# A change to a kernel

A Trainium2 kernel in raw Bass. Each change is traced through the code before it is run; then its result is given, and at the end why.

## The inputs

The reference program's inputs, by name, type and shape:

~~~text
L0_attn_x: float32 [16, 256, 128]
L0_attn_W_theta: float32 [32, 128]
L0_attn_W_phi: float32 [32, 128]
L0_attn_W_g: float32 [128, 128]
L0_ffn_w1_w: float32 [512, 128]
L0_ffn_w1_s: float32 [512]
L0_ffn_w2_w: float32 [512, 128]
L0_ffn_w2_s: float32 [512]
L0_ffn_h1_w: float32 [512, 512]
L0_ffn_h1_s: float32 [512]
L0_ffn_h2_w: float32 [512, 512]
L0_ffn_h2_s: float32 [512]
L0_ffn_w3_w: float32 [128, 512]
L0_ffn_w3_s: float32 [128]
L1_attn_W_Q: float32 [128, 128]
L1_attn_W_K: float32 [128, 128]
L1_attn_W_V: float32 [128, 128]
L1_attn_W_O: float32 [128, 128]
L1_ffn_Wr: float32 [8, 128]
L1_ffn_A: float32 [8, 64, 128]
L1_ffn_Bw: float32 [8, 128, 64]
~~~

## The kernel

This version passes the check below. Parts that the changes do not touch are left out, as marked.

~~~python
from contextlib import ExitStack
from dataclasses import dataclass, field
import numpy as np
import concourse.bass as bass
from concourse import mybir
F32 = mybir.dt.float32
F32R = mybir.dt.float32r
BF16 = mybir.dt.bfloat16
ALU = mybir.AluOpType
ACT = mybir.ActivationFunctionType
AX = mybir.AxisListType.X
NB = 16
S = 256
D = 128
HID = 512
NC = 8
TC = 512
NH = 16
# ... lines 19 to 24 left out
class Step:
# ... lines 26 to 38 left out
    emptied: list = field(default_factory=list)
    emptied2: list = field(default_factory=list)
    given: object = None
    src: object = None
    at: dict = field(default_factory=dict)
    done: float = 0.0
# ... lines 45 to 51 stand in the diff
    "up": [("P", 0.92, 1.07)], "silu": [("A", 0.57, 0.68)], "mul": [("V", 0.66, 0.75)],
    "split": [("A", 0.49, 0.6), ("V", 0.6, 0.69)], "hid": [("P", 0.92, 1.07)], "gelu": [("A", 0.69, 0.66)],
    "down": [("P", 0.92, 1.07)], "y": [("A", 0.57, 0.67)], "back": [("P", 0.37, 0.6), ("V", 0.6, 0.68)],
    "theta": [("P", 0.98, 1.05), ("A", 0.48, 0.57)], "phi": [("P", 0.44, 0.71), ("A", 0.32, 0.43)],
    "pg": [("P", 0.99, 1.06), ("A", 0.26, 0.36)], "att0": [("P", 1.08, 1.15), ("V", 0.6, 0.68)],
    "table": [("P", 1.1, 1.3), ("V", 0.6, 0.68)], "logit": [("P", 0.37, 0.55), ("V", 0.85, 0.95)],
    "tanh": [("A", 0.09, 0.2)], "gate": [("V", 0.14, 0.23)], "pick": [("G", 2.75, 2.82)], "pick_b": [("G", 1.25, 1.3)],
    "expert": [("P", 0.42, 0.6), ("V", 0.33, 0.41)],
# ... lines 60 to 74 stand in the diff
KINDS = {"up": "r", "hid": "r", "down": "r", "pass1": "h", "pass2": "h"}
# ... lines 76 to 83 stand in the diff
    def __init__(self, ids):
        self.ids, self.i = list(ids), -1
        self.free = {k: [] for k in self.ids}
    def get(self, order):
        while True:
            for k in range(len(self.ids)):
                i = self.ids[(self.i + 1 + k) % len(self.ids)]
                free = self.free[i]
                if free is not None and order.left(free) <= order.clock["P"] + AHEAD:
                    self.i = self.ids.index(i)
                    self.free[i] = None
                    return i, free
            yield
class Order:
    def __init__(self):
        self.steps, self.count = [], {}
# ... lines 100 to 102 left out
        self.sr = Ring((6, 7))
# ... lines 104 to 109 left out
        self.bank = [[] for _ in range(6)]
        self.jobs = []
        self.l0_done = set()
        self.queue = list(QUEUE)
        self.ups = 0
        self.last_down = {}
        self.dead = []
        self.first = None
        self.turn = {"prep": 0, "reloc": 0, "peaks": 0, "probs": 0}
# ... lines 119 to 124 stand in the diff
        self.outs = [0] * NC
        self.table = self.pe = ""
        self.idle_from = 0.0
        self.lay()
    def put(self, name, **k):
        n = self.count.get(name, 0)
        self.count[name] = n + 1
        st = Step(name, n, **k)
        self.steps.append(st)
        src = list(st.src) if isinstance(st.src, (list, tuple)) else [st.src]
        if name in ("hid", "down"):
            src = src[st.x:st.x + 2]
        ready = max([s.at["A"] if s.name in ("cast0", "cast1") else s.done for s in src if s is not None]
# ... lines 138 to 144 stand in the diff
            if eng == "P":
                kind = KINDS.get(name, "f")
                self.clock["P"] += 0.08 * (kind != "h" and self.pe == "h")
                self.pe = kind
            if eng == "A":
                table = "gelu" if name == "tanh" and self.table == "silu" else TABLES.get(name, self.table)
                self.clock["A"] += 1.29 * (table != self.table)
                self.table = table
            if i or name == "up":
                t = max(t, later - 0.45 * (name == "up"))
            s0 = max((ready if name in BESIDE else t) + HOPS[eng], self.clock[eng])
            if eng == "P":
                self.fill(s0)
                self.idle_from = s0 + us
            self.note(eng, s0, s0 + us, name)
            self.clock[eng] = s0 + us
            t = st.at[eng] = s0 + way[0]
        st.done = max([t] + [st.at[e] for e in st.at if name in BESIDE])
        return st
    def fill(self, t):
        free = {b: f for b, f in [*enumerate(self.bank), *self.sr.free.items()] if f}
# ... lines 166 to 179 left out
    def add(self, prio, job):
        self.jobs.append((prio, len(self.steps), job))
# ... lines 182 to 193 left out
    def until(self, t):
        while self.clock["P"] + AHEAD < t:
            yield
# ... lines 197 to 211 left out
        i, free = yield from self.lnr.get(self)
        st = self.put("stat", kind=kind, c=c, i=i, emptied=free, src=src)
        yield from self.until(st.done - 0.5)
        st = self.put("power", kind=kind, c=c, i=i, src=st)
# ... lines 216 to 223 left out
        while p and c not in self.l0_done:
            yield
        i, nm = yield from self.layer_norm("f", c, None)
        b, free = yield from self.sr.get(self)
        xt = self.put("xtf", c=c, s=s, i=i, b=b, emptied=free, src=nm)
        self.lnr.free[i] = [xt]
        self.sr.free[b] = [xt]
# ... lines 231 to 303 left out
        _, free = yield from self.yr.get(self)
        y = self.put("y", c=c, b=b, src=mm, emptied=free)
        self.bank[b] = [y]
        yield from self.until(y.done)
        b, free = yield from self.sr.get(self)
        bk = self.put("back", c=c, b=b, emptied=free, src=y)
        self.sr.free[b] = [bk]
        self.yr.free[0] = [bk]
# ... lines 312 to 316 left out
        b, free = yield from self.sr.get(self)
        xt = self.put("xta", c=c, i=i, x=x, b=b, emptied=free, emptied2=xfree, src=nm)
        self.lnr.free[i] = [xt]
        self.sr.free[b] = [xt]
        yield from self.until(xt.done)
        return x, xt
    def attn0(self, c, src):
        sr = self.sr
        x, xt = yield from self.normed_T("a", c, src)
        q, qfree = yield from self.l0r.get(self)
        b, free = yield from sr.get(self)
        th = self.put("theta", c=c, x=x, b=b, emptied=free, emptied2=qfree, src=xt)
        sr.free[b] = [th]
# ... lines 330 to 333 left out
        self.xtr.free[x] = [ph]
        yield from self.until(ph.done)
        b, free = yield from sr.get(self)
        mm = self.put("pg", c=c, b=b, emptied=free, emptied2=qfree, src=ph)
        sr.free[b] = [mm]
        yield from self.until(mm.done)
        b, free = yield from sr.get(self)
        o = self.put("att0", c=c, b=b, emptied=free, src=(mm, th))
        self.l0r.free[q] = [o]
        sr.free[b] = [o]
# ... lines 344 to 348 left out
        b, free = yield from self.sr.get(self)
        lg = self.put("logit", c=c, x=x, i=n, b=b, emptied=free, emptied2=nfree, src=xt)
        self.sr.free[b] = [lg]
# ... lines 352 to 364 left out
        self.xtr.free[x] = self.moer.free[n] = out
# ... lines 366 to 369 left out
    def prepare(self, c, src):
        sr = self.sr
# ... lines 372 to 376 left out
        b, free = yield from sr.get(self)
        xt = self.put("xtp", c=c, i=i, x=x, b=b, emptied=free, emptied2=xfree, src=nm)
        self.lnr.free[i] = [xt]
        sr.free[b] = [xt]
# ... lines 381 to 383 left out
        for side in (1, 0):
# ... lines 385 to 392 left out
            for cast, rest in (("cast0", "rest0"), ("cast1", "rest1")):
                yield from self.until(a.done - 0.3)
                a = self.put(cast, c=c, g=side, src=a)
                a = self.put(rest, c=c, g=side, src=a)
        self.rope.free[0] = []
        b, free = yield from sr.get(self)
        va = self.put("value", c=c, x=x, b=b, emptied=free)
        sr.free[b] = [va]
        self.xpr.free[x] = [va]
        for h in range(2):
            self.add(6, self.attend(2 * c + h, a, va))
    def opening(self):
        for n in range(KEPT):
            m = 1 if n < 3 else 2
            while len(self.dead) < m:
# ... lines 408 to 414 stand in the diff
        yield from self.until(max(self.left(self.qfree[u % KEPT]), prep.done - 0.5))
        rl = self.put("reloc", u=u, c=u // 2, emptied=self.qfree[u % KEPT], src=prep)
        self.qfree[u % KEPT] = None
        self.turn["reloc"] += 1
        self.add(self.lead, self.peaks(u, rl))
        while self.vfree[u % KEPT] is None:
            yield
        yield from self.until(self.left(self.vfree[u % KEPT]))
# ... lines 423 to 429 stand in the diff
        yield from self.until(rl.done)
        for i in range(8):
            k = yield from self.pair("V")
            p1 = self.put("pass1", u=u, g=i, src=rl, b=k, emptied=self.bank[k] + self.bank[k + 1])
# ... lines 434 to 440 stand in the diff
        yield from self.until(pk.done)
        b, free = yield from self.sr.get(self)
        mx = self.put("max_out", u=u, b=b, emptied=free, src=pk)
        self.hmfree = [mx]
        self.sr.free[b] = [mx]
        yield from self.until(mx.done)
        self.add(6, self.probs(u, mx))
    def probs(self, u, mx):
        while self.turn["probs"] != u or len(self.dead) < 2:
            yield
        ps = []
        for i in range(8):
            if i > 3 and i % 2 == 0:
                yield from self.until(ps[i - 3].done)
                yield from self.weigh(u, i // 2 - 2)
            while self.pbfree[i % 4] is None:
                yield
            k = yield from self.pair("A")
            p2 = self.put("pass2", u=u, g=i, b=k, src=mx, emptied=self.bank[k] + self.bank[k + 1],
                          emptied2=self.pbfree[i % 4])
            self.pbfree[i % 4] = None
            self.bank[k] = self.bank[k + 1] = [p2]
            ps.append(p2)
            if i < 7:
                yield
        self.qfree[u % KEPT] = [p2]
        self.turn["probs"] += 1
        for g in (2, 3):
# ... lines 469 to 475 stand in the diff
        self.sr.free[b] = [w]
        self.pbfree[2 * g % 4] = self.pbfree[2 * g % 4 + 1] = [w]
# ... lines 478 to 499 stand in the diff
        self.vcfree[u % 2] = [o]
        self.sr.free[b] = [o]
        self.outs[u // 2] += 1
        if self.outs[u // 2] == 2:
            o = yield from self.moe(u // 2, o, "n")
            yield from self.until(o.done)
            self.put("store", c=u // 2)
    def lay(self):
        self.put("weights", j=0)
        self.add(3, self.stream(0))
        self.add(3, self.stream(1))
        self.add(4, self.opening())
        self.run()
class Once:
    def __init__(self, e, seen=None):
        self.e, self.seen = e, dict(seen or {})
    def wait_ge(self, sem, n):
        if n > 0 and self.seen.get(id(sem), 0) < n:
            self.e.wait_ge(sem, n)
            self.seen[id(sem)] = n
def build(nc, I, out):
    order = Order()
    with ExitStack() as ctx:
        def sb(name, shape, dt=F32):
            return ctx.enter_context(nc.sbuf_tensor(name, shape, dt))
        def sem(name):
            return ctx.enter_context(nc.semaphore(name))
        X = sb("X", [128, 32, D])
        IDN = sb("IDN", [128, 128])
# ... lines 529 to 586 left out
        G = staged(first, "G", [128, 3, TC])
        WH = staged(first, "WH", [128, 5632], F32R)
        WL = staged(first, "WL", [128, 5632], F32R)
        first.close()
        QS, KS, VA = {}, {}, {}
        for n in range(KEPT):
            QS[n] = sb(f"QS{n}", [128, 8, S], BF16)
            KS[n] = sb(f"KS{n}", [128, 8, S], BF16)
            VA[n] = sb(f"VA{n}", [128, 2, NH, 32])
# ... lines 596 to 615 stand in the diff
        p_value, p_max, p_pass1, p_pass2, p_weigh = (
            sem(n) for n in ("p_value", "p_max", "p_pass1", "p_pass2", "p_weigh"))
        p_proj, p_flag = sem("p_proj"), sem("p_flag")
        a_xh, a_silu, a_gelu, a_hi, a_y, a_wh = (sem(n) for n in ("a_xh", "a_silu", "a_gelu", "a_hi", "a_y", "a_wh"))
        a_xn, a_xt, a_theta, a_phi, a_pg, a_tanh = (
            sem(n) for n in ("a_xn", "a_xt", "a_theta", "a_phi", "a_pg", "a_tanh"))
        a_xp, a_value, a_vexp, a_prob, a_ot, a_scan, a_cast = (
            sem(n) for n in ("a_xp", "a_value", "a_vexp", "a_prob", "a_ot", "a_scan", "a_cast"))
        v_stat, v_nr, v_xn, v_xl, v_h, v_lo, v_x = (
            sem(n) for n in ("v_stat", "v_nr", "v_xn", "v_xl", "v_h", "v_lo", "v_x"))
# ... lines 626 to 633 stand in the diff
        n_dk = 6 * 16
        def bank(i):
            return PSA[:, i, :]
        def chunk(c):
            return X[:, 4 * c:4 * c + 4, :].rearrange("p a d -> p (a d)")
        def cut(t, k):
            return t[:, TC * k:TC * k + TC]
        nth_down, k = {}, 0
        for st in order.steps:
# ... lines 643 to 646 left out
        for st in order.steps:
            ages[id(st)] = x_age.get(st.c, 0)
            if st.name in ("back", "att0", "expert", "proj"):
                k += 1
                x_age[st.c] = nth_x[id(st)] = k
        def emptied(w, steps):
            for st in steps:
# ... lines 654 to 685 left out
                    w.wait_ge(a_value, m)
                elif st.name == "max_out":
                    w.wait_ge(v_mt, m)
                elif st.name == "pass1":
                    w.wait_ge(v_mx, m)
                elif st.name == "pass2":
# ... lines 692 to 699 stand in the diff
            if part == 0:
                w.wait_ge(v_wh, 1)
            else:
                w.wait_ge(a_wh, part)
        def ffns_dead(w, n):
            for st in order.dead[:n]:
                w.wait_ge(p_down, nth_down[id(st)])
        def tensor(e, w, steps, lo):
# ... lines 708 to 713 left out
            for st in steps:
                n, c, b, u, g = st.n, st.c, st.b, st.u, st.g
                if st.name in ("xtf", "xta", "xtp"):
                    if st.src.name == "norm_a":
                        w.wait_ge(a_xn, st.src.n + 1)
                    else:
                        w.wait_ge(v_xn, st.src.n + 1)
                        w.wait_ge(g_xn, st.src.n + 1)
                    w.wait_ge(s_w[0], 32)
# ... lines 723 to 726 left out
                elif st.name == "up":
# ... lines 728 to 731 left out
                    term(bank(b), 128 * j, XH[st.s][:, :], XL[st.s][:, :], 0, True, True).then_inc(p_up, 1)
                    emptied(w, st.emptied2)
                    term(bank(st.b2), 512 + 128 * j, XH[st.s][:, :], XL[st.s][:, :], 0, True, True).then_inc(p_up, 1)
# ... lines 735 to 758 left out
                elif st.name == "flag":
                    w.wait_ge(v_sec, 2)
                    w.wait_ge(g_c, 1)
                    emptied(w, st.emptied)
                    e.matmul(PSA[0:1, b, 0:1], FL[:, 0:1], FS[:, 3:4], start=True, stop=True).then_inc(p_flag, 1)
                elif st.name == "theta":
                    w.wait_ge(a_xt, st.src.n + 1)
                    w.wait_ge(s_w[4], n_w4)
                    emptied(w, st.emptied)
                    e.matmul(PSA[0:32, b, :], TH[:, :], XT[:, st.x, :], start=True, stop=True).then_inc(p_theta, 1)
# ... lines 769 to 792 left out
                elif st.name == "logit":
                    w.wait_ge(a_xt, st.src.n + 1)
                    w.wait_ge(s_w[4], n_w4)
# ... lines 796 to 801 left out
                elif st.name == "table":
                    w.wait_ge(s_w[4], n_w4)
# ... lines 804 to 808 left out
                elif st.name == "expert":
                    w.wait_ge(g_wb, 4 * st.src.n + 2 * st.h + 2)
# ... lines 811 to 816 left out
                elif st.name == "qk":
                    w.wait_ge(a_xp, st.src.n + 1)
                    w.wait_ge(s_w[4], n_w4)
                    emptied(w, st.emptied)
                    e.matmul(bank(b), WQ[:, g, :], XP[:, st.x, :], start=True, stop=True).then_inc(p_qk, 1)
# ... lines 822 to 827 left out
                elif st.name == "pass1":
                    K, Q = KS[u % KEPT], QS[u % KEPT]
                    w.wait_ge(s_qs[u % KEPT], 64 * (u // KEPT + 1))
                    w.wait_ge(g_c, 4)
# ... lines 832 to 844 left out
                elif st.name == "keep":
                    w.wait_ge(g_c, 4)
# ... lines 847 to 849 left out
                elif st.name == "max_out":
                    w.wait_ge(v_peak, 3 * st.src.n + 3)
                    emptied(w, st.emptied)
                    T = PSA[0:32, b, 0:128].bitcast(BF16)
# ... lines 854 to 857 left out
                elif st.name == "pass2":
# ... lines 859 to 861 left out
                    for k in range(2):
                        for h in range(2):
                            o = PSA[:, b + h, 0:384].rearrange("p (t q) -> p t q", t=3)
# ... lines 865 to 869 left out
                elif st.name == "weigh":
                    V = VA[u % KEPT]
                    w.wait_ge(g_sel, 8 * u + 2 * g + 2)
                    w.wait_ge(a_vexp, u + 1)
                    emptied(w, st.emptied)
                    for k in range(2):
                        for v in range(4):
                            P = PB[:, (2 * g + v // 2) % 4, :, v % 2, :]
# ... lines 878 to 897 stand in the diff
                                     start=True, stop=True)
                    t.then_inc(p_proj, 1)
        def vector(e, w):
            for st in order.steps:
                n, c, b, i, u, g = st.n, st.c, st.b, st.i, st.u, st.g
                if st.name == "stat":
# ... lines 904 to 915 left out
                    e.tensor_scalar(VE[:, i, :], MV[:, i, :, 1], EPS, None, ALU.add).then_inc(v_stat, 1)
                elif st.name == "scaled":
                    w.wait_ge(g_rs, st.src.n + 1)
                    e.scalar_tensor_tensor(out=NR[:, i, :], in0=MV[:, i, :, 0], scalar=-1.0, in1=RS[:, i, :],
                                           op0=ALU.mult, op1=ALU.mult).then_inc(v_nr, 1)
                elif st.name == "norm":
                    w.wait_ge(g_rs, st.src.n + 1)
# ... lines 923 to 926 left out
                elif st.name == "xtf":
                    w.wait_ge(a_xh, n + 1)
                    e.tensor_tensor(XL[st.s][:, :], bank(b), XH[st.s][:, :], ALU.subtract).then_inc(v_xl, 1)
                elif st.name == "mul":
                    w.wait_ge(p_up, 2 * n + 2)
                    w.wait_ge(a_silu, n + 1)
                    w.wait_ge(s_w[0], 32)
                    e.scalar_tensor_tensor(out=G[:, i, :], in0=bank(b), scalar=SC[:, 4 + st.j:5 + st.j],
                                           in1=G[:, i, :], op0=ALU.mult, op1=ALU.mult).then_inc(v_h, 1)
# ... lines 936 to 940 left out
                elif st.name == "back":
                    w.wait_ge(p_back, n + 1)
                    w.wait_ge(v_x, ages[id(st)])
                    e.scalar_tensor_tensor(out=chunk(c), in0=bank(b), scalar=0.5, in1=chunk(c), op0=ALU.mult,
                                           op1=ALU.add).then_inc(v_x, 1)
                elif st.name == "expert":
# ... lines 947 to 949 left out
                    e.tensor_tensor(half, PSA[:, b, 0:256], half, ALU.add).then_inc(v_x, 1)
                elif st.name == "att0":
                    w.wait_ge(p_att0, n + 1)
                    w.wait_ge(v_x, ages[id(st)])
                    e.tensor_tensor(chunk(c), bank(b), chunk(c), ALU.add).then_inc(v_x, 1)
                elif st.name == "proj":
                    w.wait_ge(p_proj, n + 1)
                    w.wait_ge(v_x, ages[id(st)])
                    half = X[:, 2 * u:2 * u + 2, :].rearrange("p a d -> p (a d)")
                    e.tensor_tensor(half, PSA[:, b, 0:256], half, ALU.add).then_inc(v_x, 1)
                elif st.name == "weights":
                    a, z = PARTS[st.j]
                    w.wait_ge(s_w[1 + st.j], 16)
# ... lines 963 to 971 left out
                elif st.name == "flag":
                    w.wait_ge(p_flag, 1)
                    e.tensor_copy(FI[:, :], PSA[0:1, b, 0:1]).then_inc(v_flag, 1)
                elif st.name == "table":
                    w.wait_ge(p_table, n + 1)
                    e.tensor_tensor(PT[:, st.x::2, :], PSA[:, b, :].rearrange("p (k d) -> p k d", k=4),
                                    IDN[:, :].rearrange("p (o d) -> p o d", o=1).to_broadcast([128, 4, 128]),
                                    ALU.add).then_inc(v_table, 1)
                elif st.name == "logit":
# ... lines 981 to 983 left out
                    for h in range(2):
                        e.max(TOP[:, i, h, :], PSA[:, b, 8 * h:8 * h + 8]).then_inc(v_top, 1)
                    for h in range(2):
                        w.wait_ge(v_top, 2 * n + h + 1)
                        e.max_index(WHO[:, i, h, :], TOP[:, i, h, :], PSA[:, b, 8 * h:8 * h + 8]).then_inc(v_who, 1)
# ... lines 989 to 991 left out
                elif st.name == "gate":
                    w.wait_ge(a_tanh, st.src.n + 1)
                    e.tensor_scalar(GS[:, i, :, 0], TT[:, i, :], 0.25, 0.25, ALU.mult, ALU.add)
                    e.tensor_scalar(GS[:, i, :, 1], TT[:, i, :], -0.25, 0.25, ALU.mult, ALU.add).then_inc(v_gs, 1)
                elif st.name == "qk":
                    w.wait_ge(p_qk, n + 1)
                    w.wait_ge(s_w[4], n_w4)
                    w.wait_ge(g_rest, 2 * n)
                    for k, T in enumerate((COS, SIN)):
                        T = T[:, :].rearrange("p (o s) -> p o s", o=1).to_broadcast([128, 2, S])
                        e.tensor_tensor(RA[:, k, :].rearrange("p (h s) -> p h s", h=2),
                                        bank(b).rearrange("p (h s) -> p h s", h=2), T, ALU.mult).then_inc(v_turn, 1)
                    w.wait_ge(v_turn, 3 * n + 2)
                    e.stream_shuffle(RA[:, 1, :], RA[:, 1, :], [r ^ 8 for r in range(32)]).then_inc(v_turn, 1)
                elif st.name == "pass1":
                    w.wait_ge(p_pass1, n + 1)
                    e.tensor_reduce(MX[:, u % 2, :, :].rearrange("p t (l g) -> p l t g", l=2)[:, :, :, g],
                                    PSA[:, b:b + 2, 0:384].rearrange("p l (t k) -> p l t k", t=3), AX,
                                    ALU.max).then_inc(v_mx, 1)
                elif st.name == "peak":
# ... lines 1012 to 1017 left out
                    e.tensor_scalar(HM[:, :, 0, :], M[:, 0:2, :], -1.0, None, ALU.mult).then_inc(v_peak, 1)
                    w.wait_ge(v_peak, 3 * n + 2)
                    e.scalar_tensor_tensor(out=HM[:, :, 1, :], in0=M[:, 0:2, :], scalar=-1.0, in1=HM[:, :, 0, :],
                                           op0=ALU.mult, op1=ALU.subtract).then_inc(v_peak, 1)
                elif st.name == "max_out":
                    w.wait_ge(p_max, n + 1)
# ... lines 1024 to 1039 stand in the diff
                if st.name == "norm_a":
                    w.wait_ge(v_nr, st.src.n + 1)
                    for j in range(4):
                        t = e.activation(XN[:, i, j, :], X[:, 4 * c + j, :], ACT.Identity, bias=NR[:, i, j:j + 1],
                                         scale=RS[:, i, j:j + 1])
                    t.then_inc(a_xn, 1)
                elif st.name == "xtf":
                    w.wait_ge(p_xtf, n + 1)
                    e.activation(XH[st.s][:, :], bank(b), ACT.Copy).then_inc(a_xh, 1)
                elif st.name == "silu":
                    w.wait_ge(p_up, 2 * n + 1)
                    w.wait_ge(s_w[0], 32)
                    for s in st.emptied:
                        w.wait_ge(v_lo, s.n + 1)
                    e.activation(G[:, i, :], bank(b), ACT.Silu, scale=SC[:, st.j:st.j + 1]).then_inc(a_silu, 1)
                elif st.name == "gelu":
                    w.wait_ge(p_hid, n + 1)
                    k = 8 + 4 * g + st.j
                    e.activation(bank(b), bank(b), ACT.Gelu, scale=SC[:, k:k + 1]).then_inc(a_gelu, 1)
                elif st.name == "split":
# ... lines 1060 to 1064 left out
                    e.activation(cut(PH_[st.s, dst], st.j), G[:, i, :] if g == 0 else bank(b), ACT.Copy).then_inc(a_hi, 1)
                elif st.name == "y":
                    w.wait_ge(p_down, nth_down[id(st.src)])
                    w.wait_ge(p_back, n)
                    e.activation(Y[:, :], bank(b), ACT.Copy, scale=SC[:, 16:17]).then_inc(a_y, 1)
                elif st.name == "weights" and st.j:
                    a, z = PARTS[st.j]
                    w.wait_ge(s_w[1 + st.j], 16)
                    e.activation(WH[:, a:z], W5[:, a:z], ACT.Copy).then_inc(a_wh, 1)
# ... lines 1074 to 1078 left out
                elif st.name == "xta":
# ... lines 1080 to 1083 left out
                    e.activation(XT[:, st.x, :], bank(b), ACT.Copy).then_inc(a_xt, 1)
                elif st.name == "theta":
# ... lines 1086 to 1088 left out
                    e.activation(THT[:, :], PSA[0:32, b, :], ACT.Copy).then_inc(a_theta, 1)
                elif st.name == "phi":
                    w.wait_ge(p_phi, n + 1)
                    e.activation(PH[:, 2 * st.h:2 * st.h + 2, :].rearrange("p a d -> p (a d)"), PSA[:, b, 0:320],
                                 ACT.Copy).then_inc(a_phi, 1)
                elif st.name == "pg":
                    w.wait_ge(p_pg, n + 1)
                    e.activation(MM[:, :, :].rearrange("p a d -> p (a d)"), PSA[0:32, b, 0:256], ACT.Copy,
                                 scale=float(1.0 / np.sqrt(128.0))).then_inc(a_pg, 1)
# ... lines 1098 to 1100 left out
                elif st.name == "xtp":
                    w.wait_ge(p_xtp, n + 1)
                    w.wait_ge(g_c, 4)
                    for s in st.emptied2:
                        w.wait_ge(p_value, s.n + 1)
                    e.activation(XP[:, st.x, :], bank(b), ACT.Copy).then_inc(a_xp, 1)
                elif st.name in ("cast0", "cast1"):
                    k = 2 * n + (1 if st.name == "cast0" else 2)
                    if st.name == "cast0":
                        w.wait_ge(g_turn, n + 1)
                        w.wait_ge(s_dk[(c - 1) % 2][g], n_dk * ((c + 1) // 2))
                    else:
                        w.wait_ge(g_rest, 2 * n + 1)
                    e.activation(CB[:, g, k - 2 * n - 1, :], RA[:, 0, :], ACT.Copy).then_inc(a_cast, 1)
                elif st.name == "value":
                    w.wait_ge(p_value, n + 1)
                    w.wait_ge(a_scan, 3)
                    e.activation(VS[:, 4 * c:4 * c + 4, :].rearrange("p k d -> p (k d)"), bank(b),
                                 ACT.Copy).then_inc(a_value, 1)
                elif st.name == "vexp":
                    w.wait_ge(a_value, st.src.n + 1)
                    w.wait_ge(g_ones, min(u, KEPT - 1) + 1)
                    for s in st.emptied:
                        if s.name == "weigh":
                            w.wait_ge(p_weigh, s.n + 1)
                    e.activation(VA[u % KEPT][:, :, :, 0:8],
                                 VS[:, 2 * u:2 * u + 2, :].rearrange("p k (h d) -> p k h d", h=NH),
                                 ACT.Copy).then_inc(a_vexp, 1)
                elif st.name == "pass2":
                    w.wait_ge(p_pass2, n + 1)
                    ffns_dead(w, 2)
                    for s in st.emptied2:
                        w.wait_ge(p_weigh, s.n + 1)
                    e.activation(PB[:, n % 4, :, :, :].rearrange("p t l q -> p l t q"),
                                 PSA[:, b:b + 2, 0:384].rearrange("p l (t q) -> p l t q", t=3), ACT.Exp,
                                 scale=SCALE).then_inc(a_prob, 1)
                elif st.name == "weigh":
# ... lines 1138 to 1145 stand in the diff
            for st in order.steps:
                n, c, i, u, g = st.n, st.c, st.i, st.u, st.g
                if st.name == "power":
                    w.wait_ge(g_c, 2)
                    w.wait_ge(v_stat, 3 * st.src.n + 3)
                    e.tensor_tensor(RS[:, i, :], VE[:, i, :], MHALF[:, :], ALU.pow).then_inc(g_rs, 1)
                elif st.name == "norm":
                    w.wait_ge(g_rs, st.src.n + 1)
                    for j in range(2):
                        t = e.tensor_scalar(XN[:, i, j, :], X[:, 4 * c + j, :], MV[:, i, j, 0:1], RS[:, i, j:j + 1],
                                            ALU.subtract, ALU.mult)
                    t.then_inc(g_xn, 1)
                elif st.name == "mark":
                    w.wait_ge(s_w[0], 32)
                    e.tensor_copy(IDB[:, :], IDN[:, :])
                    w.wait_ge(s_w[4], n_w4)
                    e.tensor_copy(IM[:, :, :].rearrange("p a q -> p (a q)"),
                                  MASKS[:, 0:2, :].rearrange("p a q -> p (a q)")).then_inc(g_c, 1)
                    for k in range(2):
                        t = e.tensor_copy(MK[:, :, k, :], MASKS[:, 2:4, :])
                    t.then_inc(g_c, 1)
                elif st.name == "ones":
                    ffns_dead(w, st.x)
                    e.memset(KS[i][:, :, :], 1.0)
                    e.memset(VA[i][:, :, :, :], 1.0).then_inc(g_ones, 1)
                elif st.name in ("pick", "pick_b"):
                    h = 0 if st.name == "pick" else 1
                    if h == 0:
# ... lines 1174 to 1179 left out
                        w.wait_ge(g_wb, 4 * n)
                    for k, to in enumerate((WB[:, i, h, :], WT[:, h, :])):
                        t = e.tensor_tensor(to, PT[:, bass.ds(who[2 * h + k], 1), :].rearrange("p o d -> p (o d)"),
                                            GS[:, i, h, k:k + 1].to_broadcast([128, 128]), ALU.mult)
                    t.then_inc(g_wb, 1)
                    w.wait_ge(g_wb, 4 * n + 2 * h + 1)
                    e.tensor_tensor(WB[:, i, h, :], WB[:, i, h, :], WT[:, h, :], ALU.add).then_inc(g_wb, 1)
                elif st.name == "turned":
                    w.wait_ge(v_turn, 3 * n + 3)
                    e.tensor_tensor(RA[:, 0, :], RA[:, 0, :], RA[:, 1, :], ALU.add).then_inc(g_turn, 1)
                elif st.name == "rest0":
                    w.wait_ge(a_cast, 2 * n + 1)
                    e.tensor_tensor(RA[:, 0, :], RA[:, 0, :], CB[:, g, 0, :], ALU.subtract).then_inc(g_rest, 1)
                elif st.name == "rest1":
                    w.wait_ge(a_cast, 2 * n + 2)
                    e.tensor_tensor(CB[:, g, 2, :], RA[:, 0, :], CB[:, g, 1, :], ALU.subtract).then_inc(g_rest, 1)
                elif st.name == "pass2":
                    P = PB[:, n % 4, 0:2, :, :].rearrange("p t l q -> p (t l) q")
# ... lines 1198 to 1206 stand in the diff
            e.dma_start(W5[:, 0:1024], I["w5"][:, 0:1024]).then_inc(s_w[1], 16)
            e.dma_start(SC[:, :], I["sc"]).then_inc(s_w[0], 16)
            e.dma_start(W5[:, 1024:3072], I["w5"][:, 1024:3072]).then_inc(s_w[2], 16)
            e.dma_start(X[:, 4:8, :], xin[:, 4:8, :]).then_inc(s_x[1], 16)
            e.dma_start(W5[:, 3072:5632], I["w5"][:, 3072:5632]).then_inc(s_w[3], 16)
            for c in range(2, NC):
                e.dma_start(X[:, 4 * c:4 * c + 4, :], xin[:, 4 * c:4 * c + 4, :]).then_inc(s_x[c], 16)
            for dst, src in ((MASKS, "masks"), (TH[:, :], "th"), (PG[:, :], "pg"), (WR[:, :], "wr"),
                             (AE, "ae"), (BT, "bt"), (WQ[:, :, :], "wq"), (WO[:, :], "wo"),):
                e.dma_start(dst, I[src]).then_inc(s_w[4], 16)
            for T, src in ((COS, "cos"), (SIN, "sin")):
                e.dma_start(T[:, :], I[src]).then_inc(s_w[4], 16)
            places = ((slice(0, 3), slice(3, 6, 2), slice(4, 5)), (slice(2, 5), slice(0, 6, 5), slice(1, 2)))
            def spread(st, part):
                for h in range(2):
                    to = (DQ, DKK)[st.g][2 * st.c + h, places[st.g][part]].rearrange("t l w g s -> (l w g) t s")
                    m = to.shape[1]
                    e.dma_start(to, CB[:, st.g, part, S * h:S * h + S].rearrange("p (o s) -> p o s", o=1).to_broadcast(
                        [128, m, S])).then_inc(s_dk[st.c % 2][st.g], 16)
            for st in order.steps:
# ... lines 1227 to 1233 left out
                elif st.name == "rest1":
                    w.wait_ge(g_rest, 2 * n + 2)
                    spread(st, 2)
                elif st.name == "reloc":
                    for side in range(2):
                        w.wait_ge(s_dk[c % 2][side], n_dk * (c // 2 + 1))
                    w.wait_ge(g_ones, min(u, KEPT - 1) + 1)
                    for s in st.emptied:
                        if s.name == "pass2":
                            w.wait_ge(p_pass2, s.n + 1)
                    for T, src in ((KS, DKK), (QS, DQ)):
                        for h in range(2):
                            e.dma_start(T[u % KEPT][64 * h:64 * h + 48, :, :].rearrange("p g s -> p (g s)"),
                                        src[u, :, h].rearrange("t w g s -> t w (g s)")).then_inc(s_qs[u % KEPT], 16)
                elif st.name == "max_out":
                    w.wait_ge(v_mt, n + 1)
# ... lines 1250 to 1268 stand in the diff
            w.wait_ge(s_out, 16 * NC)
        block = ctx.enter_context(nc.Block())
        split = next(i for i, st in enumerate(order.steps) if st.name == "mark")
        @block.sync
        def _(e):
            sync(e, Once(e))
# ... lines 1275 to 1293 left out
def kernel(**inputs):
    import concourse.bacc as bacc
    from concourse.bass_utils import run_bass_kernel_spmd
    w = {k: np.ascontiguousarray(v) for k, v in inputs.items()}
    T = lambda a: np.ascontiguousarray(a.T)
    def rows(a):
        return np.ascontiguousarray(a.reshape(-1, 128, a.shape[1]).transpose(1, 0, 2).reshape(128, -1))
    arrays = {"x": w["L0_attn_x"]}
    arrays["w5"] = np.concatenate([T(w["L0_ffn_w1_w"]), T(w["L0_ffn_w2_w"]), rows(T(w["L0_ffn_h1_w"])),
                                   rows(T(w["L0_ffn_h2_w"])), rows(T(w["L0_ffn_w3_w"]))], axis=1)
    arrays["sc"] = np.concatenate([w[f"L0_ffn_{n}_s"].reshape(-1, 128).T for n in ("w1", "w2", "h1", "h2", "w3")],
                                  axis=1)
    arrays["th"] = T(w["L0_attn_W_theta"])
    arrays["pg"] = np.concatenate([T(w["L0_attn_W_phi"]), T(w["L0_attn_W_g"])], axis=1)
    arrays["wr"] = T(w["L1_ffn_Wr"])
    arrays["ae"] = rows(w["L1_ffn_A"].reshape(512, 128)).reshape(128, 4, 128)
    arrays["bt"] = rows(w["L1_ffn_Bw"].transpose(0, 2, 1).reshape(512, 128)).reshape(128, 4, 128)
# ... lines 1311 to 1328 stand in the diff
    arrays["cos"] = np.cos(ang).astype(f32)[:, d // 2].T
    arrays["sin"] = (np.sin(ang).astype(f32)[:, d // 2] * np.where(d % 2, f32(-1), f32(1))).T
    arrays = {k: np.ascontiguousarray(v) for k, v in arrays.items()}
    nc = bacc.Bacc("TRN2", target_bir_lowering=False, num_devices=1)
    I = {k: nc.dram_tensor(f"in_{k}", v.shape, mybir.dt.from_np(v.dtype), kind="ExternalInput").ap()
         for k, v in arrays.items()}
    out = nc.dram_tensor("out_0", (NB, S, D), F32, kind="ExternalOutput").ap()
    build(nc, I, out)
    r = run_bass_kernel_spmd(nc, [{f"in_{k}": v for k, v in arrays.items()}], core_ids=[0])
    return r.results[0]["out_0"]
~~~

## The check

Each version is built for the chip and then run in the instruction-level simulator with its race detector on. The run must end, and the outputs must be finite and agree with the reference within bounds. A version can fail by a data race, a semaphore race, a deadlock, NaN or inf, wrong values, a read of memory that it has not written, or a refusal by the build. The simulator fills memory that was never written with NaN and refuses most reads of bytes that still belong to an earlier tile.

## Change 1, to the kernel above

~~~diff
--- before.py
+++ after.py
@@ -45,7 +45,7 @@
 TAKES = {
     "weights": [("V", 2.0, 2.1)], "scan": [("A", 1.9, 2.0)], "second_parts": [("V", 0.6, 0.6)],
     "flag": [("P", 0.1, 0.2), ("V", 0.1, 0.15)], "mark": [("P", 0.1, 0.1)],
-    "stat": [("V", 1.39, 1.48)], "power": [("G", 1.02, 1.03)], "scaled": [("V", 0.07, 0.15)],
+    "stat": [("V", 1.39, 1.48)], "stat_late": [("V", 1.9, 2.0)], "power": [("G", 1.02, 1.03)], "scaled": [("V", 0.07, 0.15)],
     "norm": [("V", 0.51, 0.6), ("G", 1.54, 1.57)], "norm_a": [("A", 1.54, 1.65)],
     "xtf": [("P", 0.36, 0.6), ("A", 0.48, 0.59), ("V", 0.6, 0.69)], "xta": [("P", 0.36, 0.6), ("A", 0.48, 0.59)],
     "xtp": [("P", 0.36, 0.6), ("A", 0.48, 0.59)],
@@ -60,15 +60,13 @@
     "qk": [("P", 0.95, 1.02), ("V", 1.9, 2.05)], "turned": [("G", 1.23, 1.27)],
     "cast0": [("A", 0.52, 0.62), ("S", 0.95, 0.95), ("D", 2.5)], "rest0": [("G", 1.11, 1.16)],
     "cast1": [("A", 0.52, 0.62), ("S", 0.95, 0.95), ("D", 2.5)],
-    "rest1": [("G", 1.12, 1.16), ("S", 0.95, 0.95), ("D", 2.3)], "reloc": [("S", 2.95, 2.95), ("D", 3.6)],
+    "rest1": [("G", 1.12, 1.16), ("S", 0.95, 0.95), ("D", 2.3)], "reloc": [("S", 2.95, 2.95), ("D", 5.0)],
     "value": [("P", 0.83, 1.05), ("A", 0.48, 0.59)], "vexp": [("A", 0.31, 0.41)], "ones": [("G", 2.64, 2.7)],
-    "pass1": [("P", 0.35, 0.51), ("V", 0.868, 0.95)], "peak": [("V", 0.88, 1.0)],
-    "max_out": [("P", 0.22, 0.29), ("V", 0.2, 0.27), ("S", 1.18, 1.18), ("D", 3.2)],
+    "pass1": [("P", 0.35, 0.51), ("V", 0.868, 0.95)], "peak": [("V", 1.7, 1.8)],
+    "max_out": [("P", 0.22, 0.29), ("V", 0.2, 0.27), ("S", 1.18, 1.18), ("D", 3.8)],
     "pass2": [("P", 0.18, 0.34), ("A", 0.69, 0.81), ("G", 0.59, 0.63)],
-    "weigh": [("P", 0.79, 0.86), ("A", 0.27, 0.38)], "ot_out": [("S", 0.45, 0.45), ("D", 6.6)],
-    "vl_in": [("S", 1.12, 1.12), ("D", 3.7)], "recip": [("V", 1.66, 1.74)], "norm_out": [("G", 0.68, 0.72)],
-    "proj": [("P", 0.64, 0.71), ("V", 0.33, 0.41)], "store": [("S", 0.9, 0.9)], "sel": [("S", 0.5, 0.5)],
-    "spread": [("P", 3.6, 3.8), ("V", 2.15, 2.3)],
+    "weigh": [("P", 0.79, 0.86), ("A", 0.27, 0.38)], "upright": [("P", 0.37, 0.6), ("V", 0.5, 0.58)],
+    "flat": [("P", 0.2, 0.4), ("A", 0.3, 0.4)], "proj": [("P", 0.64, 0.71), ("V", 0.33, 0.41)], "store": [("S", 0.9, 0.9)],
 }
 HOPS = {"P": 0.06, "V": 0.04, "A": 0.04, "G": 0.08, "S": 0.05}
 BESIDE = ("norm",)
@@ -76,8 +74,8 @@
 TABLES = {"silu": "silu", "gelu": "gelu", "pass2": "exp"}
 AHEAD = 0.0
 KEPT = 4
-QUEUED = 1.5
-LEAD = 14
+QUEUED = 1.0
+LEAD = 18
 FILLED = 0.65
 QUEUE = [(0, 0), (0, 1), (0, 2)] + [(p, c - 3 * p) for c in range(3, NC) for p in (0, 1)] + [(1, 5), (1, 6), (1, 7)]
 class Ring:
@@ -119,6 +117,7 @@
         self.qfree = [None] * KEPT
         self.vfree = [None] * KEPT
         self.otfree = [[], []]
+        self.vqfree = []
         self.vcfree = [[], []]
         self.hmfree = []
         self.pbfree = [[], [], [], []]
@@ -138,7 +137,8 @@
                     + [self.left(st.emptied)])
         later = self.left(st.emptied2)
         t = ready
-        for i, (eng, us, *way) in enumerate(TAKES[name]):
+        late = name + "_late" if self.dead and name + "_late" in TAKES else name
+        for i, (eng, us, *way) in enumerate(TAKES[late]):
             if eng == "D":
                 t += us
                 continue
@@ -408,7 +408,6 @@
                 yield
             yield from self.until(self.dead[m - 1].done)
             self.qfree[n] = self.vfree[n] = [self.put("ones", i=n, x=m, src=self.dead[m - 1])]
-        self.put("sel")
     def attend(self, u, prep, va):
         while self.turn["reloc"] != u or self.qfree[u % KEPT] is None:
             yield
@@ -423,7 +422,7 @@
         self.put("vexp", u=u, src=va, emptied=self.vfree[u % KEPT])
         self.vfree[u % KEPT] = None
     def lead(self):
-        return 5.5 if self.count.get("pass1", 0) < self.count.get("pass2", 0) + LEAD else 6.5
+        return 5.95 if self.count.get("pass1", 0) < self.count.get("pass2", 0) + LEAD else 6.5
     def peaks(self, u, rl):
         while self.turn["peaks"] != u:
             yield
@@ -434,7 +433,7 @@
             self.bank[k] = self.bank[k + 1] = [p1]
             yield
         self.turn["peaks"] += 1
-        self.add(3.5, self.maxima(u, p1))
+        self.add(1, self.maxima(u, p1))
     def maxima(self, u, p1):
         yield from self.until(p1.done - 0.3)
         pk = self.put("peak", u=u, src=p1, emptied=self.hmfree)
@@ -469,7 +468,7 @@
             yield from self.until(ps[2 * g + 1].done)
             yield from self.weigh(u, g)
         self.vfree[u % KEPT] = [self.last_weigh]
-        self.add(5, self.fin(u, self.last_weigh))
+        self.add(6.2, self.fin(u, self.last_weigh))
     def weigh(self, u, g):
         b, free = yield from self.sr.get(self)
         w = self.put("weigh", u=u, g=g, b=b, emptied=free, emptied2=self.otfree[u % 2])
@@ -478,22 +477,22 @@
         self.last_weigh = w
     def fin(self, u, w):
         yield from self.until(w.done)
-        if u < NB - 1:
-            o = self.put("ot_out", u=u, c=u // 2, src=w)
-            self.otfree[u % 2] = [o]
+        while self.vqfree is None:
+            yield
+        out, vqfree, self.vqfree = [], self.vqfree, None
+        for h in range(2):
+            b, free = yield from self.sr.get(self)
+            o = self.put("upright", u=u, h=h, b=b, emptied=free, emptied2=vqfree, src=w)
+            self.sr.free[b] = [o]
+            out.append(o)
+        self.otfree[u % 2] = [o]
         while self.vcfree[u % 2] is None:
             yield
-        if u < NB - 1:
-            yield from self.until(o.done - 0.5)
-            ld = self.put("vl_in", u=u, src=o, emptied=self.vcfree[u % 2])
-            self.vcfree[u % 2] = None
-            yield from self.until(ld.done)
-            rc = self.put("recip", u=u, src=ld)
-            on = self.put("norm_out", u=u, src=rc)
-        else:
-            b, free = yield from self.sr.get(self)
-            on = self.put("spread", u=u, b=b, src=w, emptied=free, emptied2=self.vcfree[u % 2])
-            self.sr.free[b] = [on]
+        yield from self.until(o.done)
+        b, free = yield from self.sr.get(self)
+        on = self.put("flat", u=u, b=b, emptied=free, emptied2=self.vcfree[u % 2], src=o)
+        self.vqfree = self.sr.free[b] = [on]
+        self.vcfree[u % 2] = None
         yield from self.until(on.done)
         b, free = yield from self.sr.get(self)
         o = self.put("proj", c=u // 2, u=u, b=b, emptied=free, src=on)
@@ -596,20 +595,17 @@
         PB = sb("PB", [128, 4, 3, 2, 128])
         OT = [sb(f"OT{n}", [128, 4, S]) for n in range(2)]
         VC = sb("VC", [128, 2, S])
-        LC = sb("LC", [128, 2, S])
-        SEL = sb("SEL", [128, 8, 128])
+        VQ = sb("VQ", [128, 2, 128])
+        RC = sb("RC", [128, 2, NH])
         PSA = ctx.enter_context(nc.psum_tensor("PSA", [128, 8, 512], F32))
         DQ = nc.dram_tensor("dq", [NB, 6, 2, 8, 8, S], BF16)
         DKK = nc.dram_tensor("dk", [NB, 6, 2, 8, 8, S], BF16)
-        DO = nc.dram_tensor("do", [NB, 4, 32, 4, S], F32)
         s_w = [sem(f"s_w{i}") for i in range(5)]
         s_x = [sem(f"s_x{i}") for i in range(NC)]
         s_dk = [[sem(f"s_dq{c}"), sem(f"s_dk{c}")] for c in range(2)]
         s_qs = [sem(f"s_qs{u}") for u in range(KEPT)]
         s_m = [sem(f"s_m{u}") for u in range(KEPT)]
-        s_dv = [sem(f"s_dv{u}") for u in range(2)]
-        s_vl = [sem(f"s_vl{u}") for u in range(2)]
-        s_out, s_sel, p_spread, v_on = sem("s_out"), sem("s_sel"), sem("p_spread"), sem("v_on")
+        s_out, p_up_right, p_flat, v_vq, a_vc = (sem(n) for n in ("s_out", "p_up_right", "p_flat", "v_vq", "a_vc"))
         p_xtf, p_up, p_hid, p_down, p_back = (sem(n) for n in ("p_xtf", "p_up", "p_hid", "p_down", "p_back"))
         p_xta, p_theta, p_phi, p_pg, p_att0 = (sem(n) for n in ("p_xta", "p_theta", "p_phi", "p_pg", "p_att0"))
         p_logit, p_table, p_expert, p_xtp, p_qk = (sem(n) for n in ("p_logit", "p_table", "p_expert", "p_xtp", "p_qk"))
@@ -626,8 +622,8 @@
         v_wh, v_wl, v_sec, v_flag = (sem(n) for n in ("v_wh", "v_wl", "v_sec", "v_flag"))
         v_top, v_who, v_both, v_df, v_gs, v_table = (sem(n) for n in ("v_top", "v_who", "v_both", "v_df", "v_gs", "v_table"))
         v_turn, v_mx, v_peak, v_mt, v_rc = (sem(n) for n in ("v_turn", "v_mx", "v_peak", "v_mt", "v_rc"))
-        g_c, g_rs, g_xn, g_ones, g_wb, g_turn, g_rest, g_sel, g_on = (
-            sem(n) for n in ("g_c", "g_rs", "g_xn", "g_ones", "g_wb", "g_turn", "g_rest", "g_sel", "g_on"))
+        g_c, g_rs, g_xn, g_ones, g_wb, g_turn, g_rest, g_sel = (
+            sem(n) for n in ("g_c", "g_rs", "g_xn", "g_ones", "g_wb", "g_turn", "g_rest", "g_sel"))
         xin = I["x"].rearrange("b (c p) d -> p (b c) d", p=128)
         xout = out.rearrange("b (c p) d -> p (b c) d", p=128)
         n_w4 = 10 * 16
@@ -692,8 +688,10 @@
                     w.wait_ge(a_prob, m)
                 elif st.name == "weigh":
                     w.wait_ge(a_ot, m)
-                elif st.name == "spread":
-                    w.wait_ge(v_on, 2)
+                elif st.name == "upright":
+                    w.wait_ge(v_vq, m)
+                elif st.name == "flat":
+                    w.wait_ge(a_vc, m)
                 else:
                     assert False, st.name
         def wh_done(w, part):
@@ -878,20 +876,22 @@
                             t = e.matmul(PSA[32 * v:32 * v + 32, b, 128 * k:256], V[:, k, 4 * g + v, :],
                                          P[:, 1, :] if k else P[:, 0::2, :], start=(k == 0), stop=(k == 1))
                     t.then_inc(p_weigh, 1)
-                elif st.name == "spread":
+                elif st.name == "upright":
                     w.wait_ge(a_ot, st.src.n + 1)
-                    w.wait_ge(s_sel, 16)
-                    emptied(w, st.emptied)
-                    for k in range(2):
-                        for q in range(4):
-                            t = e.matmul(PSA[:, b, 256 * k:256 * k + 256], SEL[:, 4 * k + q, :], OT[u % 2][:, q, :],
-                                         start=(q == 0), stop=(q == 3))
-                    t.then_inc(p_spread, 1)
+                    w.wait_ge(s_w[0], 32)
+                    emptied(w, st.emptied)
+                    for q in range(4):
+                        t = e.transpose(PSA[:, b, 128 * q:128 * q + 128], OT[u % 2][:, q, 128 * st.h:128 * st.h + 128],
+                                        IDN[:, :])
+                    t.then_inc(p_up_right, 1)
+                elif st.name == "flat":
+                    w.wait_ge(v_vq, st.src.n + 1)
+                    emptied(w, st.emptied)
+                    for h in range(2):
+                        t = e.transpose(PSA[:, b, 128 * h:128 * h + 128], VQ[:, h, :], IDN[:, :])
+                    t.then_inc(p_flat, 1)
                 elif st.name == "proj":
-                    if st.src.name == "spread":
-                        w.wait_ge(v_on, 2)
-                    else:
-                        w.wait_ge(g_on, st.src.n + 1)
+                    w.wait_ge(a_vc, st.src.n + 1)
                     emptied(w, st.emptied)
                     for k in range(2):
                         t = e.matmul(PSA[:, b, 128 * k:128 * k + 128], VC[:, u % 2, 128 * k:128 * k + 128], WO[:, :],
@@ -1024,16 +1024,16 @@
                     if u >= 2:
                         w.wait_ge(s_m[(u - 2) % KEPT], 32 * ((u - 2) // KEPT + 1))
                     e.tensor_copy(MT[:, u % 2, :], PSA[0:32, b, 0:128].bitcast(BF16)).then_inc(v_mt, 1)
-                elif st.name == "recip":
-                    w.wait_ge(s_vl[u % 2], 32 * (u // 2 + 1))
-                    e.reciprocal(LC[:, u % 2, :], LC[:, u % 2, :]).then_inc(v_rc, 1)
-                elif st.name == "spread":
-                    w.wait_ge(p_spread, 1)
+                elif st.name == "upright":
+                    O = bank(b).rearrange("p (m r) -> p m r", r=32)
+                    w.wait_ge(p_up_right, n + 1)
+                    e.reciprocal(RC[:, st.h, :], O[:, :, 8]).then_inc(v_rc, 1)
+                    w.wait_ge(v_rc, n + 1)
                     for s in st.emptied2:
-                        w.wait_ge(p_proj, s.n + 1)
-                    e.reciprocal(LC[:, u % 2, :], PSA[:, b, 256:512]).then_inc(v_on, 1)
-                    w.wait_ge(v_on, 1)
-                    e.tensor_tensor(VC[:, u % 2, :], PSA[:, b, 0:256], LC[:, u % 2, :], ALU.mult).then_inc(v_on, 1)
+                        w.wait_ge(p_flat, s.n + 1)
+                    e.tensor_tensor(VQ[:, st.h, :].rearrange("p (m r) -> p m r", r=8), O[:, :, 0:8],
+                                    RC[:, st.h, :].rearrange("p (m o) -> p m o", o=1).to_broadcast([128, NH, 8]),
+                                    ALU.mult).then_inc(v_vq, 1)
         def scalar(e, w):
             for st in order.steps:
                 n, c, b, i, u, g = st.n, st.c, st.b, st.i, st.u, st.g
@@ -1138,8 +1138,13 @@
                     w.wait_ge(p_weigh, n + 1)
                     ffns_dead(w, 2)
                     for s in st.emptied2:
-                        w.wait_ge(s_dv[u % 2], 16 * (s.u // 2 + 1))
+                        w.wait_ge(p_up_right, s.n + 1)
                     e.activation(OT[u % 2][:, g, :], PSA[:, b, 0:256], ACT.Copy).then_inc(a_ot, 1)
+                elif st.name == "flat":
+                    w.wait_ge(p_flat, n + 1)
+                    for s in st.emptied2:
+                        w.wait_ge(p_proj, s.n + 1)
+                    e.activation(VC[:, u % 2, :], PSA[:, b, 0:256], ACT.Copy).then_inc(a_vc, 1)
         def gpsimd(e, w):
             e.memset(FS[:, 3:4], 1.0).then_inc(g_c, 1)
             e.memset(MHALF[:, :], -0.5).then_inc(g_c, 1)
@@ -1198,9 +1203,6 @@
                     w.wait_ge(a_prob, n + 1)
                     e.affine_select(out=P, in_=P, compare_op=ALU.is_ge, fill=0.0, base=0,
                                     pattern=[[0, 4], [1, 128]], channel_multiplier=-1).then_inc(g_sel, 1)
-                elif st.name == "norm_out":
-                    w.wait_ge(v_rc, st.src.n + 1)
-                    e.tensor_tensor(VC[:, u % 2, :], VC[:, u % 2, :], LC[:, u % 2, :], ALU.mult).then_inc(g_on, 1)
         def sync(e, w):
             e.dma_start(X[:, 0:4, :], xin[:, 0:4, :]).then_inc(s_x[0], 16)
             e.dma_start(IDN[:, :], I["ident"]).then_inc(s_w[0], 16)
@@ -1250,19 +1252,6 @@
                     for m in range(2):
                         e.dma_start(QS[u % KEPT][48 + m:113 + m:64, :, :],
                                     MT[16 * m:16 * m + 16, u % 2, :]).then_inc(s_m[u % KEPT], 16)
-                elif st.name == "ot_out":
-                    w.wait_ge(a_ot, st.src.n + 1)
-                    e.dma_start(DO[u].rearrange("v r g t -> (v r) g t"), OT[u % 2][:, :, :]).then_inc(s_dv[u % 2], 16)
-                elif st.name == "vl_in":
-                    w.wait_ge(s_dv[u % 2], 16 * (u // 2 + 1))
-                    for s in st.emptied:
-                        w.wait_ge(p_proj, s.n + 1)
-                    for T, r in ((VC, 0), (LC, 8)):
-                        e.dma_start(T[:, u % 2, :], DO[u, :, r:r + 8, :, :].rearrange(
-                            "v r g t -> v (r g) t")).then_inc(s_vl[u % 2], 16)
-                elif st.name == "sel":
-                    ffns_dead(w, 2)
-                    e.dma_start(SEL[:, :, :], I["sel"]).then_inc(s_sel, 16)
                 elif st.name == "store":
                     w.wait_ge(v_x, ages[id(st)])
                     e.dma_start(xout[:, 4 * c:4 * c + 4, :], X[:, 4 * c:4 * c + 4, :]).then_inc(s_out, 16)
@@ -1311,18 +1300,13 @@
     order = np.arange(128).reshape(8, 2, 8).transpose(1, 2, 0).reshape(-1)
     q, k = w["L1_attn_W_Q"], w["L1_attn_W_K"]
     arrays["wq"] = np.stack([q[order].T, k[order].T, w["L1_attn_W_V"].T], axis=1)
-    arrays["wo"] = w["L1_attn_W_O"].T[np.arange(128).reshape(4, 4, 8).transpose(1, 2, 0).reshape(-1)]
+    arrays["wo"] = T(w["L1_attn_W_O"])
     f32 = np.float32
     arrays["ident"] = np.eye(128, dtype=f32)
     rows2 = np.arange(128).reshape(2, 64)
     both = lambda a: np.concatenate([a[rows2].transpose(1, 0, 2)] * 2, axis=0)
     arrays["masks"] = np.concatenate([both(np.eye(128, dtype=f32)), both(np.triu(np.full((128, 128), NEG, f32), 1))],
                                      axis=1)
-    v, r, q = np.meshgrid(np.arange(4), np.arange(8), np.arange(4), indexing="ij")
-    sel = np.zeros((128, 8, 128), f32)
-    sel[32 * v + r, q, 32 * v + 4 * r + q] = 1
-    sel[32 * v + 8, 4 + q, 32 * v + 4 * r + q] = 1
-    arrays["sel"] = sel
     inv = (f32(10000.0) ** (f32(-2.0) * np.arange(4, dtype=f32) / f32(8))).astype(f32)
     ang = np.arange(S, dtype=f32)[:, None] * inv
     d = order % 8
~~~

### Trace

1. Hunks in order.
- TAKES: adds "stat_late", retimes several steps, and replaces ot_out, vl_in, recip, norm_out, sel and spread by "upright" and "flat".
- QUEUED and LEAD are retuned, and `vqfree` is added.
- `put` uses `_late` timings once `dead` is non-empty.
- `put("sel")` is removed, and the priorities of lead, maxima and fin change.
- `fin` now puts two "upright", one "flat" and one "proj" on ring banks 6/7.
- SBUF: LC and SEL go; VQ [128,2,128] and RC [128,2,16] come. DRAM DO goes.
- Semaphores s_dv, s_vl, s_sel, p_spread, v_on and g_on go; p_up_right, p_flat, v_vq and a_vc come.
- `emptied`: upright waits v_vq, flat waits a_vc.
- Tensor gains transposes; vector gains reciprocal and multiply; scalar gains the flat copy, and its weigh now waits p_up_right.
- GpSimd norm_out and three sync steps go.
- Host: `wo` loses its permutation, and `sel` goes.

2. Layout. Weigh g writes partitions 32v..32v+31 from `V[:, k, 4 * g + v, :]`, so head m = 4g+v.
- Rows 0..7 are values. Row 8 comes from the memset 1.0 and is the sum.
- Upright transposes `OT[:, q, 128h:128h+128]` into columns 128q..128q+127, so column = 128q+32v+r = 32m+r.
- `"p (m r) -> p m r", r=32` gives m = 0..15, matching NH = 16. `O[:, :, 8]` is the sum.
- VQ column = 8m+r, the natural head order. Flat transposes it to VC[feature, 128h+token].
- Proj contracts over the feature with `T(W_O)` unpermuted. The old permutation matched (v r g). The new order needs none, so the values agree.

3. Legality.
- Four fp32 transposes fill 4×128 = 512 columns, one bank. The Trainium skill, "PSUM — Partial Sum Buffer", states that four transposes packed in one bank are fine because nothing accumulates. Its warning on 1- and 2-byte transposes does not apply to fp32.
- OT, VQ and IDN are all F32.
- The vector multiply has one PSUM input (O) and one SBUF input (RC), which is within the one-PSUM-input limit.
- SBUF shrinks by 2048+4096 bytes and grows by 1024+128 per partition. Semaphores drop by 8 and rise by 4.

4. OT.
- Upright waits `a_ot >= st.src.n + 1`, the fourth weigh of u (n = 4u+3). ScalarE's queue is FIFO, so the earlier three copies precede it.
- Can weigh u+2 overwrite OT[u%2] early? It waits p_up_right for `emptied2=self.otfree[u % 2]`, and `weigh` has no wait for that entry to be set. The question is whether fin(u) sets it before weigh(u+2, 0) is put.
- Both now and before, the entry is set inside `fin`. Three things change: fin's priority moves from 5 to 6.2 against probs at 6, fin needs two `sr.get` calls, and it waits on `vqfree`.
- Between `add(fin(u))` and weigh(u+2, 0), probs(u+1) puts eight pass2 and four weighs, and probs(u+2) puts four more pass2. These jobs yield on `until`, `pair` and `pbfree`.
- The modelled pass2 costs 0.69 on A against 0.18 on P, so probs is often waiting. That is about 12×0.69 ≈ 8 units, against about 1.7 for the two uprights.
- `run` is left out, so the exact order cannot be formed from the printed lines. If fin(u) were late, the wait would name upright(u−2), and the ScalarE write would be unordered with the TensorE read. This is possible, but not shown.

5. RC.
- The multiply waits `v_rc >= n + 1`; there is one increment per upright, so n = 0, 1, …, 31 give 1, 2, …, 32. This closes the same-engine read after write.
- Reciprocal n+2 overwrites `RC[:, h]`, which multiply n read. Is that ordered?
- `vqfree` is None from the start of fin(u) until flat(u) is put, so upright(u+1) is always put after flat(u).
- On TensorE, flat(u) waits `v_vq >= 2u+2`, since src is upright h=1 with n = 2u+1. The transposes of upright(u+1) follow in program order and raise p_up_right, on which reciprocal 2u+2 waits.
- The chain covers both multiplies of u.

6. VQ.
- Flat reads both halves after v_vq reaches 2u+2.
- The next write waits `p_flat >= s.n + 1` for `emptied2=vqfree`, which is [flat(u)].
- For u=0 the list is [] and nothing has read VQ yet. For u=1 the wait is p_flat ≥ 1. For u=15 it is p_flat ≥ 15.
- Both halves are written before the first flat, so no unwritten bytes are read.

7. VC.
- Flat's copy waits p_flat ≥ n+1 and p_proj of `vcfree[u % 2]`.
- `vcfree` becomes None at flat and [proj] afterwards, and fin(u+2) spins while it is None. For u=2 the wait is on proj(0).
- Proj waits `a_vc >= st.src.n + 1`. Write and read are both ordered.

8. Banks 6/7.
- Upright's readers are both on VectorE. The multiply runs after the reciprocal through v_rc, and `emptied` waits v_vq ≥ m, so the bank is released after both reads.
- Flat's only reader is the ScalarE copy, released by a_vc.
- Each producer calls `emptied(w, st.emptied)` first, and `sr.free[b]` is restored directly after each put. Proj's restore is `self.sr.free[b] = [o]`.
- No two engines share a bank without a semaphore.

9. Fin order and counts.
- Could fin(u+1) take `vqfree` before fin(u)? It is added a whole probs later.
- All waits use `st.src.n`, `s.n` or the step's own n, so they hold in either order.
- p_up_right, v_rc and v_vq rise once per upright. p_flat and a_vc rise once per flat.
- Each semaphore has a single in-order engine as its incrementer, so no wait is ambiguous.

10. Removed blocks.
- The sync engine loses waits on a_ot, s_dv, p_proj and `ffns_dead(w, 2)`. Did later DMAs rest on them?
- reloc keeps s_dk, g_ones and p_pass2. The g_ones wait carries `ffns_dead(w, st.x)` from "ones".
- max_out keeps v_mt, and store keeps v_x.
- VQ and RC take the place of LC and SEL, which overlie staged FFN memory. Their first writes follow p_up_right, then a_ot, and weigh's copy has `ffns_dead(w, 2)`. The reuse is therefore ordered.
- GpSimd loses a v_rc wait, and its pass2 step keeps a_prob.

11. Retiming. Does MX[u%2] survive LEAD = 18?
- pass1(u+2) writes the half that peak(u) reads, and the vector pass1 step waits only p_pass1.
- maxima now has priority 1, so peak(u) is put just after the last pass1 of u, ahead of the eight pass1 of u+1.
- Peak's own waits (lines 1012 to 1017) are left out.
- MT keeps its s_m wait, HM keeps `hmfree`, and QS/KS keep `qfree`.

12. Deadlock. Apart from `v_rc` (VectorE's own reciprocal) and `s_w[0]` (the first loads), every new wait names a step put earlier, or the same step on its upstream engine (P before V, P before A). All engines walk `order.steps` in the same order, so no cycle forms. `vqfree` is released by flat, which needs the two uprights of u, proj(u−2) and ring banks.

13. Weighing. No fault certain on every schedule was found. Layout, legality and counts close. The riskiest new access is weigh(u+2)'s ScalarE write to OT[u%2]. It is closed by `w.wait_ge(p_up_right, s.n + 1)` provided `self.otfree[u % 2] = [o]` runs first, which the window in step 4 makes likely but does not prove. The forecast is a pass, with a data race on OT as the leading alternative.

Verdict before the run: it passes the check (chance of passing: 72 in 100).

### Result

The version failed with a data race.

~~~text
RaceCondition: Single-core race (core 0)
READ(OT0) without proper synchronization with prior op WRITE(OT0) which is Activation instruction #663, but this READ is only synchronized with Activation instructions through #662.
Prior Instruction I-16822 : ACT Activation wait:S[p_weigh]>=36 out=[dt.float32@OT0_set+768:[[1024, 128], [1, 256]]] in=[dt.float32@PSA_set+3584:[[4096, 128], [1, 256]], 0, 1, 0] func=ActivationFunctionType.Copy  update:S[a_ot]++1
Current Instruction I-4989 :  PE Matmult out=[dt.float32@PSA_set+3456:[[4096, 128], [1, 128]]] in=[dt.float32@IDN_set:[[128, 128], [1, 128]], dt.float32@OT0_set+896:[[1024, 128], [1, 128]]] start_tensor_calc=True stop_tensor_calc=True is_transpose=True tile_size=(128, 128) tile_position=(0, 0)  update:S[p_up_right]++1
~~~

## Trying a fix

Step 4 found it: weigh 35 (`p_weigh>=36`, unit 8, g=3) overwrites OT0 before a late `upright`, h=1, of an earlier even unit, because unset `otfree` still names an older reader. The entry must be claimed; `hmfree` has the same slip.

~~~diff
--- before.py
+++ after.py
@@ -437,5 +437,8 @@
     def maxima(self, u, p1):
         yield from self.until(p1.done - 0.3)
+        while self.hmfree is None:
+            yield
         pk = self.put("peak", u=u, src=p1, emptied=self.hmfree)
+        self.hmfree = None
         yield from self.until(pk.done)
         b, free = yield from self.sr.get(self)
@@ -469,6 +472,9 @@
             yield from self.weigh(u, g)
         self.vfree[u % KEPT] = [self.last_weigh]
+        self.otfree[u % 2] = None
         self.add(6.2, self.fin(u, self.last_weigh))
     def weigh(self, u, g):
+        while self.otfree[u % 2] is None:
+            yield
         b, free = yield from self.sr.get(self)
         w = self.put("weigh", u=u, g=g, b=b, emptied=free, emptied2=self.otfree[u % 2])
~~~

A weigh of unit u+2 is now put only after both uprights of u, so its `p_up_right` wait names the right reader. The claim is taken before any ring bank, and `fin` needs only earlier units, so no cycle of the planner is seen. Counts and space stay. The changed order may expose another unclaimed buffer or a stall in the left-out `run`; neither seems likely, so a pass is favoured. Chance of passing: 82 in 100.

The patched version passed the check.

The run confirms that holding `weigh` until `fin` records its last reader removes the race. The patch cures it and keeps the whole change, giving up the early placing of unit u+2's weighs, with the pass2 steps behind them in `probs`, and of the next unit's `peak`. The `hmfree` hunk was not run alone, so it is unproven, and the patched version was not run on a chip. Likewise, no printed line holds pass1 of u+2, which refills `MX[u % 2]`, behind peak of u.

## Why change 1 failed

A wait orders a write after a read only if it names that read's step or a step ordered after it. Before the change `otfree` was unguarded too; `fin` at priority 5 put ot_out with no ring bank, which likely kept it in time.

A chip would be harmed (not run). The upright would read u=8's data, or a mix, since the Trainium skill, "Trainium Architecture — The Big Picture", states that engines are ordered only by semaphores.

The trace in hindsight. Step 4 found the gap, "`weigh` has no wait for that entry to be set", then discounted it: "about 12×0.69 ≈ 8 units, against about 1.7 for the two uprights". This assumed that `fin` gets a turn and a ring bank whenever probs yields. The printed code offers no such line.

The count of twelve was not assured either: `self.turn["probs"] += 1` comes before the weighs g=2 and g=3 of u, and weigh g=2 refills `pbfree[0]` and `pbfree[1]`, so two pass2 of u+1 can be put before fin(u) is added. Each upright needs one of the two banks of `Ring((6, 7))`, shared with weigh, max_out, flat and proj. The diff moved fin from 5 to 6.2, past probs at 6 and lead at 5.95; `run`, which uses these numbers, is left out.

The contrast was also printed: `pbfree`, `vcfree`, `vqfree`, `qfree` and `vfree` are all set to None and waited on. `otfree` is not, nor is `hmfree`, which step 11 took as kept; the patched version claims both. Step 11's "ahead of the eight pass1 of u+1" does not follow either: `maxima` can yield at `until(p1.done - 0.3)` after `self.turn["peaks"] += 1` has let peaks of u+1 go on.

Step 13 named the race as the leading alternative but called the access "closed", provided that `otfree` is set first. No line enforced that condition, so it was an open fault and should have set the forecast. Step 5's "n = 2u+1" holds only if fins run in order of u, but its chain holds in either order, since the wait uses `st.src.n`.

To carry over. When a change delays the job that records a buffer's last reader (a new priority, added ring or buffer waits), or lets the next writer be put earlier, check that the next writer blocks until that record is set. Modelled timing slack does not close the gap; only an order that the code enforces does, such as a guard line in the scheduler.
